# A change to a kernel

A Trainium2 kernel in raw Bass. Each change is traced through the code before it is run; then its result is given, and at the end why.

## The inputs

From the reference program:

~~~python
kernel_name = 'mk_adj_ffn_d1_adj_256_5d840a'
~~~

The reference program's inputs, by name, type and shape:

~~~text
x: float32 [4096, 256]
adj: int32 [4096, 4096]
L0_gnn_W: float32 [4, 256, 64]
L0_gnn_a: float32 [4, 128, 1]
L0_ffn_ln1_w: float32 [256]
L0_ffn_ln2_w: float32 [256]
L0_ffn_wq: float32 [256, 256]
L0_ffn_wk: float32 [128, 256]
L0_ffn_wv: float32 [128, 256]
L0_ffn_wo: float32 [256, 256]
L0_ffn_router_w: float32 [8, 256]
L0_ffn_w1: float32 [8, 682, 256]
L0_ffn_w2: float32 [8, 256, 682]
L0_ffn_w3: float32 [8, 682, 256]
~~~

## The kernel

This version passes the check below. Parts that the changes do not touch are left out, as marked.

~~~python
from contextlib import ExitStack
import numpy as np
import concourse.bass as bass
from concourse import mybir
P = 128
N = 4096
C = 256
KC = C // P
NT = N // P
CH = 512
NC = N // CH
TPC = CH // P
H = 4
D = C // H
DA = D + 1
PARTS = 3
GW = PARTS * DA
KV = 2
VW = 2 * (D + 1)
QKW = 6 * P
# ... lines 21 to 29 left out
RANK = slice(0, E)
EDGES = slice(E, E + NC)
UPTO = slice(E + NC, E + NC + E * E)
SLOT = slice(E + NC + E * E, E + NC + E * E + SLOTS)
ROW = slice(E + NC + E * E + SLOTS, E + NC + E * E + SLOTS + 1)
# ... lines 35 to 46 left out
    def sb(self, name, shape, dt=F32):
        return self.ctx.enter_context(self.nc.sbuf_tensor(name, shape, dt))
# ... lines 49 to 51 left out
    def sem(self, name):
        if not self.sems:
            self.ctx.callback(self.clear)
        self.sems.append(self.nc.alloc_semaphore(name=name))
        return self.sems[-1]
# ... lines 57 to 59 left out
class Chain:
    def __init__(self, eng, sem):
        self.eng, self.sem, self.base, self.n = eng, sem, 0, 0
    def at(self, base):
        self.base, self.n = base, 0
    def step(self, ins):
        self.n += 1
        ins.then_inc(self.sem, 1)
        self.eng.wait_ge(self.sem, self.base + self.n)
def spread(ap, axis, count):
    ap = ap.unsqueeze(axis)
    shape = list(ap.shape)
    shape[axis] = count
    return ap.to_broadcast(shape)
def inverse_root(chain, v, root, y, t, roots_out, n):
    chain.eng.wait_ge(roots_out, n)
    chain.step(chain.eng.reciprocal(y, root))
    chain.step(chain.eng.tensor_tensor(t, y, y, ALU.mult))
    chain.step(chain.eng.tensor_tensor(t, t, v, ALU.mult))
    chain.step(chain.eng.tensor_scalar(t, t, -0.5, 1.5, ALU.mult, ALU.add))
    chain.step(chain.eng.tensor_tensor(y, y, t, ALU.mult))
def graph_prepare(nc, io, keep):
    with ExitStack() as ctx:
        m = Pool(nc, ctx)
        x = m.sb("gp_x", [P, NT, C])
        w = m.sb("gp_w", [P, KC, C + 2 * H])
        w_t = m.sb("gp_wt", [D, H, C])
        a_t = m.sb("gp_a", [D, 2 * H])
        ident = m.sb("gp_ident", [P, P])
        mean_of = m.sb("gp_ones", [P, P])
        st = m.sb("gp_stats", [P, NT, 6])
        mu = m.sb("gp_mu", [P, NT])
        var = m.sb("gp_var", [P, NT])
        tmp = m.sb("gp_tmp", [P, NT])
        root = m.sb("gp_root", [P, NT])
        rstd = m.sb("gp_rstd", [P, NT])
        xn = m.sb("gp_xn", [P, 2, C])
        xt = m.sb("gp_xt", [P, 2, KC, P])
        wh = m.sb("gp_wh", [P, NT, H, DA])
        rows = m.sb("gp_rows", [H, N])
        cm = m.sb("gp_cmax", [P, H])
        ca = m.sb("gp_call", [P, H])
        s2, s1 = keep.s2, keep.s1
        e2 = m.sb("gp_e2", [P, NT, H])
        f2 = m.sb("gp_f2", [P, NT, H])
        d2 = m.sb("gp_d2", [P, NT, H])
# ... lines 106 to 117 stand in the diff
        set_up = m.sem("gp_set_up")
        stats_done = m.sem("gp_stats_done")
        var_done = m.sem("gp_var_done")
        root_done = m.sem("gp_root_done")
        xn_done = m.sem("gp_xn_done")
        xn_turned = m.sem("gp_xn_turned")
        xt_kept = m.sem("gp_xt_kept")
        wh_done = m.sem("gp_wh_done")
        rows_done = m.sem("gp_rows_done")
        wh_kept = m.sem("gp_wh_kept")
        rows_kept = m.sem("gp_rows_kept")
        scores_kept = m.sem("gp_scores_kept")
        summed = m.sem("gp_summed")
        mean_kept = m.sem("gp_mean_kept")
        max_done = m.sem("gp_max_done")
        all_max = m.sem("gp_all_max")
        exps_in = m.sem("gp_exps_in")
        exps_done = m.sem("gp_exps_done")
        val_done = m.sem("gp_val_done")
        hi_done = m.sem("gp_hi_done")
        rest_done = m.sem("gp_rest_done")
        mid_done = m.sem("gp_mid_done")
# ... lines 140 to 150 stand in the diff
            sp.dma_start(ident[:], io["ident"]).then_inc(loaded, 16)
            sp.dma_start(mean_of[:], io["mean_of"]).then_inc(loaded, 16)
            sp.wait_ge(rows_kept, NT)
            sp.dma_start(io["s1_rows"], rows[:]).then_inc(stored, 16)
            sp.wait_ge(stored, 16)
        @block.tensor
        def _(pe):
            pe.wait_ge(loaded, 16 * LOADS)
            for k in range(KC):
                for h in range(H):
                    for s in range(2):
                        col = k * 2 * H + (1 - s) * H + h
                        last = pe.matmul(ps_m[:, col:col + 1], w_t[:, h, k * P:(k + 1) * P],
# ... lines 164 to 187 stand in the diff
            last.then_inc(summed, 1)
        @block.scalar
# ... lines 190 to 200 stand in the diff
                    act.activation(s2[:, bass.ds(i * 2 + b, 1), :], ps_w[b][:, C:C + H].unsqueeze(1), ACT.Copy)
# ... lines 202 to 249 stand in the diff
            dve.tensor_reduce(cm[:], s2[:].rearrange("p t h -> p h t"), AX.X, ALU.max).then_inc(max_done, 1)
            dve.wait_ge(all_max, 1)
            dve.tensor_tensor(d2[:], s2[:], spread(ca[:], 1, NT), ALU.subtract).then_inc(exps_in, 1)
            chain.step(dve.tensor_tensor(u[:], s1[:], spread(ca[:], 1, NT), ALU.add))
# ... lines 254 to 278 stand in the diff
    chain.step(dve.tensor_scalar(mu[:], mu[:], 0.5, None, ALU.mult))
    chain.step(dve.tensor_tensor(tmp[:], st[:, :, 1], st[:, :, 4], ALU.subtract))
    chain.step(dve.tensor_tensor(tmp[:], tmp[:], tmp[:], ALU.mult))
    chain.step(dve.tensor_tensor(var[:], st[:, :, 2], st[:, :, 5], ALU.add))
    chain.step(dve.tensor_scalar(var[:], var[:], 1.0 / C, None, ALU.mult))
    chain.step(dve.scalar_tensor_tensor(var[:], tmp[:], 0.25, var[:], ALU.mult, ALU.add))
    if raw_var is not None:
        chain.step(dve.tensor_copy(raw_var[:], var[:]))
    dve.tensor_scalar(var[:], var[:], 1e-5, None, ALU.add).then_inc(var_done, 1)
def graph_attention(nc, io, keep):
    QJ = N // 4
    NP2 = NT // 2
    STEPS = H * NP2
    MASKS = 4
    AHEAD = TPC
    with ExitStack() as ctx:
        m = Pool(nc, ctx)
        nat = m.sb("ga_nat", [P, 4, TPC, QJ], BF16)
        no_edge = m.sb("ga_no_edge", [P, NT, CH], BF16)
        identb = m.sb("ga_identb", [P, P], BF16)
        s1b = m.sb("ga_s1b", [P, H, CH])
        sign = m.sb("ga_sign", [P, 2, 2, CH], BF16)
        pos = m.sb("ga_pos", [P, MASKS, 2, CH], BF16)
        neg = m.sb("ga_neg", [P, MASKS, 2, CH], BF16)
        out = m.sb("ga_out", [P, TPC, C])
        xr = m.sb("ga_xr", [P, TPC, C])
        te = m.sb("ga_te", [P, TPC, DA])
        tf = m.sb("ga_tf", [P, TPC, DA])
        lone = m.sb("ga_lone", [P, TPC, 1])
        den = m.sb("ga_den", [P, TPC, 1])
        acc = [m.bank(f"ga_acc{b}", F32, TPC) for b in range(2)]
        ps_t = [acc[1][:, b * 512:(b + 1) * 512].bitcast(BF16) for b in range(AHEAD)]
        cast_in = m.sem("ga_cast_in")
        adj_in = [m.sem(f"ga_adj_in{q}") for q in range(4)]
        rows_in = [m.sem(f"ga_rows_in{h}") for h in range(H)]
        x_in = m.sem("ga_x_in")
        turned = m.sem("ga_turned")
# ... lines 316 to 325 left out
        COUNTED = TAIL - 1
        TAIL_AT = NP2 - TAIL
        @block.gpsimd
        def _(pool):
            pool.dma_start(identb[:], io["ident"]).then_inc(cast_in, 16)
            for q in range(4):
                pool.dma_start(nat[:, q], io["adj"][0:CH, q * QJ:(q + 1) * QJ].rearrange("(t p) j -> p t j", p=P)).then_inc(adj_in[q], 16)
            with pool.Fori(1, NC) as c:
                for q in range(4):
                    pool.wait_ge(turned, c * NP2 + ((q + 1) * (NP2 // 4) - NP2))
                    src = io["adj"][bass.ds(c * CH, CH), q * QJ:(q + 1) * QJ].rearrange("(t p) j -> p t j", p=P)
                    pool.dma_start(nat[:, q], src).then_inc(adj_in[q], 16)
        @block.sync
        def _(sp):
            def load_rows(c, h):
                sp.dma_start(s1b[:, h, :], io["s1_rows"][h, bass.ds(c * CH, CH)].partition_broadcast(P)).then_inc(rows_in[h], 16)
            def load_x(c):
                sp.dma_start(xr[:], io["x"][bass.ds(c * CH, CH), :].rearrange("(t p) f -> p t f", p=P)).then_inc(x_in, 16)
            def store(c):
                sp.wait_ge(steps, c * (H * COUNTED) + H * COUNTED)
                sp.dma_start(io["x1"][bass.ds(c * CH, CH), :].rearrange("(t p) f -> p t f", p=P), out[:]).then_inc(stored, 16)
# ... lines 347 to 349 left out
            with sp.Fori(0, NC - 1) as c:
# ... lines 351 to 358 left out
        def _(pe):
            pe.wait_ge(cast_in, 16)
            with pe.Fori(0, NC) as c:
                def turn(n):
                    q, k, b = n // (NP2 // 4), n % (NP2 // 4), n % AHEAD
                    if k == 0:
                        pe.wait_ge(adj_in[q], c * 16 + 16)
                    if n >= AHEAD:
                        pe.wait_ge(no_edge_kept[n % 2], c * (NP2 // 2) + (n - AHEAD) // 2 + 1)
                    for j in range(2):
                        for it in range(TPC):
                            last = pe.transpose(ps_t[b][:, j * CH + it * P:j * CH + (it + 1) * P],
                                                nat[:, q, it, (2 * k + j) * P:(2 * k + j + 1) * P], identb[:])
                    last.then_inc(turned, 1)
                pe.wait_ge(sums_read, c * H)
                for n in range(AHEAD):
                    turn(n)
                for h in range(H):
# ... lines 377 to 381 left out
                    for n in range(NP2):
                        if h == 0 and n + AHEAD < NP2:
                            turn(n + AHEAD)
                        step = h * NP2 + n
                        for r, (mask, ready, g) in enumerate(((pos, pos_done, keep.ge), (neg, neg_done, keep.gf))):
# ... lines 387 to 395 left out
        def _(act):
            with act.Fori(0, NC) as c:
                def keep_edges(n):
# ... lines 399 to 401 left out
                    act.activation(no_edge[:, 2 * n:2 * n + 2, :], ps_t[n % AHEAD].rearrange("p (j i) -> p j i", j=2), ACT.Relu,
# ... lines 403 to 415 left out
        def _(dve):
            with dve.Fori(0, NC) as c:
                def keep_edges(n):
                    dve.wait_ge(turned, c * NP2 + (n + 1))
                    dve.tensor_scalar(no_edge[:, 2 * n:2 * n + 2, :], ps_t[n % AHEAD].rearrange("p (j i) -> p j i", j=2), 0.0, None,
                                      ALU.is_le).then_inc(no_edge_kept[1], 1)
                def tail(h, k):
# ... lines 423 to 425 left out
                    def by(f):
                        return spread(f[:, bass.ds(c * TPC, TPC), h], 2, DA)
                    cols = slice(h * D, (h + 1) * D)
                    done = h * COUNTED + (k if k < 2 else k - 1)
                    if done > 0:
                        dve.wait_ge(steps, c * (H * COUNTED) + done)
# ... lines 432 to 444 left out
                    elif k == 5:
                        ins = dve.tensor_scalar(lone[:], te[:, :, D:DA], 0.0, None, ALU.is_equal)
                    elif k == 6:
                        ins = dve.tensor_tensor(den[:], te[:, :, D:DA], lone[:], ALU.add)
# ... lines 449 to 452 left out
                    elif k == 9:
                        ins = dve.tensor_tensor(tf[:, :, 0:D], lone[:].to_broadcast([P, TPC, D]), spread(keep.mean[:, cols], 1, TPC), ALU.mult)
                    elif k == 10:
                        ins = dve.tensor_tensor(te[:, :, 0:D], te[:, :, 0:D], tf[:, :, 0:D], ALU.add)
                    elif k == 11:
                        if h == 0:
                            dve.wait_ge(x_in, c * 16 + 16)
# ... lines 460 to 496 left out
        last = pe.matmul(out, ll, rh, start=False, stop=stop and k == n - 1, skip_group_check=shared)
    return last
def project_qkv(nc, io, keep):
    with ExitStack() as ctx:
# ... lines 501 to 504 left out
        wh = m.sb("pq_wh", [P, KC, QKW + P], F32R)
        wl = m.sb("pq_wl", [P, KC, QKW + P], F32R)
        ln1 = m.sb("pq_ln1", [P, KC])
        ident = m.sb("pq_ident", [P, P])
        trig = [m.sb(f"pq_trig{b}", [P, 2, CH]) for b in range(2)]
        st = m.sb("pq_stats", [P, NT, 6])
        mu = m.sb("pq_mu", [P, NT])
# ... lines 512 to 514 left out
        rstd = m.sb("pq_rstd", [P, NT])
# ... lines 516 to 523 left out
        ps_t = [m.bank(f"pq_ps_t{k}") for k in range(KC)]
# ... lines 525 to 527 left out
        loaded = m.sem("pq_loaded")
        x1_in = [m.sem(f"pq_x1_in{q}") for q in range(4)]
        trig_in = [m.sem(f"pq_trig_in{b}") for b in range(2)]
        wh_done = m.sem("pq_wh_done")
        wl_done = m.sem("pq_wl_done")
        dve_steps = m.sem("pq_dve_steps")
        stats_done = m.sem("pq_stats_done")
# ... lines 535 to 556 left out
        LOADS = 3
        MOVES = 6
        def run(eng, chunk):
            with eng.Fori(0, NC // 2 - 1) as pair:
                for b in range(2):
                    chunk(pair * 2 + b, b, pair, False)
            for b in range(2):
                chunk(NC - 2 + b, b, NC // 2 - 1, b == 1)
        @block.sync
        def _(sp):
            def load_trig(c, b):
                sp.dma_start(trig[b][:], io["trig"][:, :, bass.ds(c * CH, CH)]).then_inc(trig_in[b], 16)
            def chunk(c, b, pair, last):
# ... lines 570 to 573 left out
                at = bass.ds(c * CH, CH)
# ... lines 575 to 582 left out
                tiles = bass.ds(c * TPC, TPC)
                for g in range(KV):
                    sp.dma_start(io["va"][g, :, tiles, :], va[:, tiles, g, :].bitcast(F32)).then_inc(stored, 16)
            for q in range(4):
                sp.dma_start(y[:, 8 * q:8 * q + 8, :], io["x1"].rearrange("(t p) f -> p t f", p=P)[:, 8 * q:8 * q + 8, :]).then_inc(x1_in[q], 16)
                if q == 0:
                    sp.dma_start(raw[:], io["w_qkv"].rearrange("(k p) o -> p k o", p=P)).then_inc(loaded, 16)
                    sp.dma_start(ln1[:], io["ln1"]).then_inc(loaded, 16)
                    sp.dma_start(ident[:], io["ident"]).then_inc(loaded, 16)
            load_trig(0, 0)
            sp.wait_ge(ones_set, 2)
            run(sp, chunk)
# ... lines 595 to 598 left out
        def _(pool):
            pool.memset(va[:, :, :, D:DA].bitcast(F32), 1.0).then_inc(ones_set, 1)
            pool.memset(va[:, :, :, DA + D:VW].bitcast(F32), 0.0).then_inc(ones_set, 1)
            pool.wait_ge(ones_set, 2)
        @block.scalar
        def _(act):
            def high_part(c, b):
                act.wait_ge(turned, c + 1)
                for k in range(KC):
                    act.activation(hh[b][:, k, :], ps_t[k][:], ACT.Copy, scale=ln1[:, k:k + 1]).then_inc(hh_done, 1)
            def chunk(c, b, pair, last):
                act.wait_ge(moved[b], pair * (16 * MOVES))
                for j in range(3):
# ... lines 612 to 615 left out
                    act.activation(rh[b][:, j, :], ta[:, j, :], ACT.Copy).then_inc(rh_done, 1)
                act.wait_ge(v_done, c + 1)
                act.activation(va[:, bass.ds(c * TPC, TPC), :, 0:D].rearrange("p t g d -> p (t g) d"),
                               ps_v[:].rearrange("p (t g d) -> p (t g) d", g=KV, d=D), ACT.Copy).then_inc(vh_done, 1)
            act.wait_ge(loaded, 16 * LOADS)
            act.activation(wh[:], raw[:], ACT.Copy).then_inc(wh_done, 1)
# ... lines 622 to 626 left out
            run(act, chunk)
        @block.tensor
        def _(pe):
            def turn(c):
                pe.wait_ge(hn_done, c * TPC + TPC)
                for k in range(KC):
                    for it in range(TPC):
                        last = pe.transpose(ps_t[k][:, it * P:(it + 1) * P], hn[:, it, k * P:(k + 1) * P], ident[:])
                last.then_inc(turned, 1)
            def chunk(c, b, pair, last_chunk):
# ... lines 637 to 639 left out
                for j in range(3):
                    if j == 2 and not last_chunk:
                        turn(c + 1)
                    pe.wait_ge(tb_done, c * 3 + max(0, j - 1))
                    pe.wait_ge(ta_done, c * 3 + max(0, j - 1))
                    for s, ps in ((0, ps_a), (1, ps_b)):
                        col = slice((2 * j + s) * P, (2 * j + s + 1) * P)
# ... lines 647 to 655 left out
            pe.wait_ge(loaded, 16 * LOADS)
            pe.wait_ge(wh_done, 1)
# ... lines 658 to 661 left out
        def _(dve):
            chain = Chain(dve, dve_steps)
            def normalise(c):
                for it in range(TPC):
                    t = c * TPC + it
                    dve.tensor_scalar(hn[:, it:it + 1, :], y[:, bass.ds(t, 1), :], rstd[:, bass.ds(t, 1)], None, ALU.mult).then_inc(hn_done, 1)
            def low_part(c, b):
                for k in range(KC):
                    dve.wait_ge(hh_done, c * KC + (k + 1))
                    dve.scalar_tensor_tensor(hl[b][:, k, :], ps_t[k][:], ln1[:, k:k + 1], hh[b][:, k, :].bitcast(F32), ALU.mult,
                                             ALU.subtract).then_inc(hl_done, 1)
            def chunk(c, b, pair, last):
# ... lines 674 to 676 left out
                dve.wait_ge(trig_in[b], pair * 16 + 16)
                dve.wait_ge(moved[b], pair * (16 * MOVES))
                for j in range(3):
# ... lines 680 to 690 left out
                    dve.tensor_tensor(rl[b][:, j, :], ta[:, j, :], rh[b][:, j, :].bitcast(F32), ALU.subtract).then_inc(rl_done, 1)
                dve.wait_ge(vh_done, c + 1)
                vt = va[:, bass.ds(c * TPC, TPC), :, :].rearrange("p t g d -> p (t g) d")
                dve.tensor_tensor(vt[:, :, DA:DA + D], ps_v[:].rearrange("p (t g d) -> p (t g) d", g=KV, d=D),
                                  vt[:, :, 0:D].bitcast(F32), ALU.subtract).then_inc(vl_done, 1)
            dve.wait_ge(loaded, 16 * LOADS)
            dve.wait_ge(wh_done, 1)
            dve.tensor_tensor(wl[:], raw[:], wh[:].bitcast(F32), ALU.subtract).then_inc(wl_done, 1)
            for t in range(NT):
                if t % 8 == 0:
                    dve.wait_ge(x1_in[t // 8], 16)
                dve.bn_stats(st[:, t, :], y[:, t, :]).then_inc(stats_done, 1)
            dve.wait_ge(stats_done, NT)
# ... lines 704 to 708 left out
            with dve.Fori(0, NT // 4) as i:
                for b in range(4):
                    t = i * 4 + b
                    dve.tensor_scalar(y[:, bass.ds(t, 1), :], y[:, bass.ds(t, 1), :], mu[:, bass.ds(t, 1)], rstd[:, bass.ds(t, 1)],
                                      ALU.subtract, ALU.mult).then_inc(y_done, 1)
# ... lines 714 to 718 left out
def sequence_attention(nc, io, keep):
    with ExitStack() as ctx:
        m = Pool(nc, ctx)
        identb = m.sb("sa_identb", [P, P], BF16)
        ident = m.sb("sa_ident", [P, P])
# ... lines 724 to 790 left out
        def _(sp):
            sp.dma_start(ident[:], io["ident"]).then_inc(const_in, 16)
            sp.wait_ge(zeros_set, 1)
            with sp.Fori(0, KV) as g:
                for n, (c, b) in enumerate(ROUNDS):
# ... lines 796 to 798 left out
                    if n in BLANKED_AT:
                        at = g * (SLOTS * CH // KV) + BLANKED_AT.index(n) * BLANK
                        sp.dma_start(io["sorted_rows"][bass.ds(at, BLANK), :].rearrange("(p r) f -> p (r f)", p=P), zeros[:]).then_inc(blanked, 16)
# ... lines 802 to 805 left out
        def _(pool):
            pool.memset(onesf[:], 1.0).then_inc(ones_set, 1)
            pool.memset(zeros[:], 0.0).then_inc(zeros_set, 1)
            for tile, name in ((identb, "ident"), (late_k, "late_k"), (late_q, "late_q")):
                pool.dma_start(tile[:], io[name]).then_inc(cast_in, 16)
            with pool.Fori(0, KV) as g:
                rows = bass.ds(g * D, D)
                pool.wait_ge(p_used, g * SECOND)
                def load_kv(tiles, done):
                    at = slice(tiles.start * P, tiles.stop * P)
                    pool.dma_start(ks[0:D, at], io["k_high"][rows, at]).then_inc(done, 16)
                    pool.dma_start(ks[D:P, at], io["k_low"][rows, at]).then_inc(done, 16)
                    pool.dma_start(kb[0:D, at], io["k_high"][rows, at]).then_inc(done, 16)
                    pool.dma_start(va[:, tiles], io["va"][bass.ds(g, 1), :, tiles, :].rearrange("g p t d -> (g p) t d")).then_inc(done, 16)
# ... lines 820 to 910 left out
        def _(act):
            act.wait_ge(ones_set, 1)
            act.activation(ones[:], onesf[:, 0:DA], ACT.Copy).then_inc(ones_set, 1)
# ... lines 914 to 917 left out
            with act.Fori(0, KV) as g:
                def keep_shift(n):
                    act.wait_ge(spread_done, g * R + (n + 1))
                    act.wait_ge(p_used, g * SECOND + (second_before[n - 2] if n >= 3 else 0))
                    act.activation(qb[n % 3][D:DA, :], ps_m[D:DA, :], ACT.Copy).then_inc(shift_done, 1)
                def keep_sums(n):
                    act.wait_ge(p_used, g * SECOND + second_before[n + 1])
                    act.wait_ge(y_turned, g * R + n)
                    act.activation(ysb[:], ps_y[0:DA, :], ACT.Copy).then_inc(y_kept, 1)
# ... lines 927 to 930 left out
                def high_part(n, i):
# ... lines 932 to 934 left out
                    act.activation(ph[step % 3][:, lo:CH], ps_s[step % 3][:, lo:CH], ACT.Copy).then_inc(ph_done, 1)
# ... lines 936 to 946 left out
        def _(dve):
            dve.wait_ge(const_in, 16)
            with dve.Fori(0, KV) as g:
# ... lines 950 to 955 left out
                def shift(n):
# ... lines 957 to 962 left out
                    for it in range(TPC):
                        dve.tensor_scalar(dg[:, it, :], ident[:], m4[n % 2][:, it:it + 1], -1.0, ALU.mult, ALU.mult).then_inc(diag_done, 1)
                def finish(n):
                    dve.wait_ge(y_turned, g * R + (n + 1))
                    px = ps_x[:, 0:TPC * DA].rearrange("p (t d) -> p t d", d=DA)
                    dve.reciprocal(rec[:].unsqueeze(2), px[:, :, D:DA]).then_inc(rec_done, 1)
                    dve.wait_ge(rec_done, g * R + (n + 1))
                    dve.wait_ge(stored[n % 2], g * (8 * R) + 16 * (n // 2))
                    dve.tensor_tensor(yo[n % 2][:], px[:, :, 0:D], spread(rec[:], 2, D), ALU.mult).then_inc(y_done, 1)
                maxima(0, range(len(first[0])))
                shift(0)
                for n in range(R):
                    for i, (kt, lo) in enumerate(second[n]):
                        step = second_before[n] + i
                        dve.wait_ge(ph_done, g * SECOND + (step + 1))
                        dve.tensor_tensor(pl[step % 3][:, lo:CH], ps_s[step % 3][:, lo:CH], ph[step % 3][:, lo:CH].bitcast(F32),
                                          ALU.subtract).then_inc(pl_done, 1)
# ... lines 980 to 986 left out
def join_and_route(nc, io, keep):
    with ExitStack() as ctx:
        m = Pool(nc, ctx)
        y = keep.y
        ident = m.sb("jr_ident", [P, P])
# ... lines 992 to 999 left out
        before = m.sb("jr_before", [P, P], BF16)
# ... lines 1001 to 1030 left out
        ps_t = [[m.bank(f"jr_ps_t{b}{k}") for k in range(KC)] for b in range(2)]
# ... lines 1032 to 1034 left out
        loaded = m.sem("jr_loaded")
# ... lines 1036 to 1066 left out
        exps_done = m.sem("jr_exps_done")
# ... lines 1068 to 1070 left out
        LOADS = 5
        @block.sync
        def _(sp):
            sp.dma_start(wo[:], io["w_o"].rearrange("(k p) o -> p k o", p=P)).then_inc(loaded, 16)
            sp.dma_start(ident[:], io["ident"]).then_inc(loaded, 16)
            sp.dma_start(wr[:], io["w_r"].rearrange("(k p) o -> p k o", p=P)).then_inc(loaded, 16)
            sp.dma_start(ln2[:], io["ln2"]).then_inc(loaded, 16)
            sp.dma_start(plan[:], io["plan"]).then_inc(loaded, 16)
            with sp.Fori(0, NC // 2) as i:
                for b in range(2):
                    sp.wait_ge(ya_turned, i * 2 + b)
                    sp.dma_start(ya[b][:], io["ya"][bass.ds((i * 2 + b) * CH, CH), :].rearrange("(t p) f -> p t f", p=P)).then_inc(ya_in[b], 16)
# ... lines 1083 to 1089 left out
        def _(pool):
            pool.dma_start(before[:], io["before"]).then_inc(cast_in, 16)
            pool.memset(ones[:], 1.0).then_inc(ones_set, 1)
            for c in range(NC):
                tiles = slice(c * TPC, (c + 1) * TPC)
                pool.wait_ge(x1_in[c % 2], 16 * (c // 2 + 1))
                pool.wait_ge(hn_turned, c + 1)
                pool.tensor_tensor(y[:, tiles, :], y[:, tiles, :], ya[c % 2][:], ALU.add).then_inc(x1_added, 1)
# ... lines 1098 to 1110 left out
        def _(pe):
            pe.wait_ge(loaded, 16 * LOADS)
# ... lines 1113 to 1170 left out
        def _(act):
            act.wait_ge(loaded, 16 * LOADS)
            act.activation(woh[:], wo[:], ACT.Copy).then_inc(high_done, 1)
            act.activation(wrh[:], wr[:], ACT.Copy).then_inc(high_done, 1)
# ... lines 1175 to 1190 left out
            for c in range(NC):
# ... lines 1192 to 1201 left out
                act.activation(lt[:, b, :], ps_l[0:E, :], ACT.Copy).then_inc(lt_kept, 1)
            act.wait_ge(shifted, 1)
            act.activation(lg[:], lg[:], ACT.Exp).then_inc(exps_done, 1)
            act.wait_ge(expert_in[0], 16)
            act.activation(keep.wh[0][:], keep.raw[0][:], ACT.Copy).then_inc(expert_high, 1)
        @block.vector
        def _(dve):
            chain = Chain(dve, steps)
            dve.wait_ge(high_done, 2)
            dve.tensor_tensor(wol[:], wo[:], woh[:].bitcast(F32), ALU.subtract).then_inc(low_done, 1)
            dve.tensor_tensor(wrl[:], wr[:], wrh[:].bitcast(F32), ALU.subtract).then_inc(low_done, 1)
# ... lines 1213 to 1225 left out
            def normalise(c):
                tiles = slice(c * TPC, (c + 1) * TPC)
                dve.tensor_tensor(hn[:, tiles, :], y[:, tiles, :], spread(r2[:, tiles], 2, C), ALU.mult).then_inc(hn_done, 1)
# ... lines 1229 to 1246 left out
            dve.tensor_tensor(lg[:], lg[:], spread(one[:], 2, E), ALU.subtract).then_inc(shifted, 1)
            dve.wait_ge(exps_done, 1)
# ... lines 1249 to 1298 left out
            dve.tensor_tensor(keep.wl[0][:], keep.raw[0][:], keep.wh[0][:].bitcast(F32), ALU.subtract).then_inc(expert_low, 1)
# ... lines 1300 to 1302 left out
def experts(nc, io, keep):
    PIECE = EW // PIECES
    TURN_AT = MT - 3
    with ExitStack() as ctx:
        m = Pool(nc, ctx)
        ident = m.sb("ex_ident", [P, P])
# ... lines 1309 to 1321 left out
        loaded = m.sem("ex_loaded")
# ... lines 1323 to 1343 left out
        def run(eng, slot):
            with eng.Fori(0, SLOTS // 2) as pair:
                for b in range(2):
                    slot(pair * 2 + b, b, pair, False)
            slot(SLOTS - 1, 0, SLOTS // 2, True)
        @block.sync
        def _(sp):
            def load(s, b):
                sp.dma_start(rows[b][:], io["sorted_rows"][bass.ds(s * CH, CH), :].rearrange("(t p) f -> p t f", p=P)).then_inc(rows_in[b], 16)
            def slot(s, b, pair, last):
# ... lines 1354 to 1358 left out
                sp.dma_start(io["expert_rows"][bass.ds(s * CH, CH), :].rearrange("(t p) f -> p t f", p=P), out[b][:]).then_inc(stored[b], 16)
            sp.dma_start(ident[:], io["ident"]).then_inc(loaded, 16)
            sp.dma_start(ln2[:], io["ln2"]).then_inc(loaded, 16)
# ... lines 1362 to 1373 left out
        def _(pe):
            def turn(s, b, pair, k):
                if k == 0:
                    pe.wait_ge(rows_in[b], pair * 16 + 16)
                for it in range(TPC):
                    last = pe.transpose(ps_x[k][:, it * P:(it + 1) * P], rows[b][:, it, k * P:(k + 1) * P], ident[:])
                last.then_inc(turned, 1)
# ... lines 1381 to 1415 left out
            pe.wait_ge(loaded, 32)
# ... lines 1417 to 1422 left out
        def _(act):
            def hidden(base, mt):
# ... lines 1425 to 1430 left out
                act.activation(ph[mt % 3][0:tall(mt), :], prod[mt % 2][0:tall(mt), :], ACT.Copy).then_inc(ph_done, 1)
            def split_rows(s, b, k):
                act.wait_ge(turned, s * KC + (k + 1))
                act.activation(xh[b][:, k, :], ps_x[k][:], ACT.Copy, scale=ln2[:, k:k + 1]).then_inc(xh_done, 1)
            def slot(s, b, pair, last):
                for mt in range(MT):
                    if mt > 0:
                        hidden(s * MT, mt)
                    if mt < PIECES and not last:
                        if mt == 0:
                            act.wait_ge(used, s * MT)
                            act.wait_ge(expert_in[1 - b], pair * 16 + 16 * b)
                        at = slice(mt * PIECE, (mt + 1) * PIECE)
                        act.activation(keep.wh[1 - b][:, at], keep.raw[1 - b][:, at], ACT.Copy).then_inc(high_split, 1)
# ... lines 1445 to 1450 left out
                act.wait_ge(stored[b], pair * 16)
                act.activation(out[b][:, 0:2, :], ps_o[0][:].rearrange("p (t f) -> p t f", t=2), ACT.Copy).then_inc(out_act, 1)
            act.wait_ge(loaded, 32)
# ... lines 1454 to 1458 left out
        def _(dve):
            def hidden(base, mt):
# ... lines 1461 to 1468 left out
                dve.tensor_tensor(pl[mt % 3][0:n, :], prod[mt % 2][0:n, :], ph[mt % 3][0:n, :].bitcast(F32),
                                  ALU.subtract).then_inc(pl_done, 1)
            def split_rows(s, b, k):
                dve.wait_ge(xh_done, s * KC + (k + 1))
                dve.scalar_tensor_tensor(xl[b][:, k, :], ps_x[k][:], ln2[:, k:k + 1], xh[b][:, k, :].bitcast(F32),
                                         ALU.mult, ALU.subtract).then_inc(xl_done, 1)
            def slot(s, b, pair, last):
                for mt in range(MT):
                    if mt > 0:
                        hidden(s * MT, mt)
                    if mt < PIECES and not last:
                        at = slice(mt * PIECE, (mt + 1) * PIECE)
                        dve.wait_ge(high_split, s * PIECES + (mt + 1))
                        dve.tensor_tensor(keep.wl[1 - b][:, at], keep.raw[1 - b][:, at], keep.wh[1 - b][:, at].bitcast(F32),
                                          ALU.subtract).then_inc(low_split, 1)
# ... lines 1484 to 1489 left out
                dve.wait_ge(stored[b], pair * 16)
# ... lines 1491 to 1495 left out
def combine(nc, io, keep):
    RING = 4
    with ExitStack() as ctx:
# ... lines 1499 to 1507 left out
        def _(pool):
            for t in range(NT):
                if t >= RING:
                    pool.wait_ge(added, t - RING + 1)
                for r in range(2):
                    pool.indirect_dma_start(got[t % RING][r][:], None, io["expert_rows"],
                                            bass.IndirectOffsetOnAxis(keep.place[:, r, t:t + 1], 0)).then_inc(row_in[t % RING][r], 16)
        @block.vector
        def _(dve):
            for t in range(NT):
                for r, done in enumerate((half, added)):
# ... lines 1519 to 1521 left out
                    dve.scalar_tensor_tensor(y[:, t, :], got[t % RING][r][:], keep.share[:, r, t:t + 1], y[:, t, :],
                                             ALU.mult, ALU.add).then_inc(done, 1)
# ... lines 1524 to 1537 left out
def build(nc, io, stages=(1, 3, 5)):
    scratch(nc, io)
    if 1 in stages:
        keep = Keep()
# ... lines 1542 to 1548 left out
            keep.ge = g.sb("ge", [P, NT * H, GW], BF16)
            keep.gf = g.sb("gf", [P, NT * H, GW], BF16)
            graph_prepare(nc, io, keep)
            graph_attention(nc, io, keep)
    keep = Keep()
    with ExitStack() as ctx:
        g = Pool(nc, ctx)
        keep.y = g.sb("y", [P, NT, C])
# ... lines 1557 to 1644 left out
    io = {name: nc.dram_tensor(name, a.shape, mybir.dt.from_np(a.dtype), kind="ExternalInput").ap() for name, a in arrays.items()}
# ... lines 1646 to 1648 left out
~~~

## The check

Each version is built for the chip and then run in the instruction-level simulator with its race detector on. The run must end, and the outputs must be finite and agree with the reference within bounds. A version can fail by a data race, a semaphore race, a deadlock, NaN or inf, wrong values, a read of memory that it has not written, or a refusal by the build. The simulator fills memory that was never written with NaN and refuses most reads of bytes that still belong to an earlier tile.

## Change 1, to the kernel above

~~~diff
--- before.py
+++ after.py
@@ -106,12 +106,13 @@
         u = m.sb("gp_u", [P, NT, H])
         u2 = m.sb("gp_u2", [P, NT, H])
         um = m.sb("gp_um", [P, NT, H])
-        val = m.sb("gp_val", [P, 2, TPC * H, DA])
+        val = x[:].rearrange("p t f -> p (t f)")[:, 0:4 * TPC * H * DA].rearrange("p (n e a d) -> p n e a d", n=2, e=2, d=DA)
         ps_t = [m.bank(f"gp_ps_t{b}") for b in range(2)]
         ps_w = [m.bank(f"gp_ps_w{b}") for b in range(2)]
         ps_r = [m.bank(f"gp_ps_r{b}") for b in range(2)]
         ps_m = m.bank("gp_ps_m")
         loaded = m.sem("gp_loaded")
+        x_in = [m.sem(f"gp_x_in{q}") for q in range(4)]
         wa_done = m.sem("gp_wa_done")
         wa_kept = m.sem("gp_wa_kept")
         dve_steps = m.sem("gp_dve_steps")
@@ -140,11 +141,15 @@
         lo_done = m.sem("gp_lo_done")
         stored = m.sem("gp_stored")
         block = ctx.enter_context(nc.Block())
-        LOADS = 9
+        LOADS = 5
+        def run(eng, pair):
+            with eng.Fori(0, NT // 2 - 1) as i:
+                pair(i, False)
+            pair(NT // 2 - 1, True)
         @block.sync
         def _(sp):
             for q in range(4):
-                sp.dma_start(x[:, 8 * q:8 * q + 8, :], io["x"].rearrange("(t p) f -> p t f", p=P)[:, 8 * q:8 * q + 8, :]).then_inc(loaded, 16)
+                sp.dma_start(x[:, 8 * q:8 * q + 8, :], io["x"].rearrange("(t p) f -> p t f", p=P)[:, 8 * q:8 * q + 8, :]).then_inc(x_in[q], 16)
             sp.dma_start(w[:, :, 0:C], io["w_cat"].rearrange("(k p) o -> p k o", p=P)).then_inc(loaded, 16)
             sp.dma_start(w_t[:], io["w_t"].rearrange("h o f -> o h f")).then_inc(loaded, 16)
             sp.dma_start(a_t[:], io["a_t"]).then_inc(loaded, 16)
@@ -164,24 +169,31 @@
                                          a_t[:, 2 * h + s:2 * h + s + 1], start=True, stop=True)
             last.then_inc(wa_done, 1)
             pe.wait_ge(wa_kept, 1)
-            with pe.Fori(0, NT // 2) as i:
-                for b in range(2):
-                    pe.wait_ge(xn_done, i * 2 + (b + 1))
-                    pe.wait_ge(xt_kept, i * 2 + b)
-                    for k in range(KC):
-                        last = pe.transpose(ps_t[b][:, k * P:(k + 1) * P], xn[:, b, k * P:(k + 1) * P], ident[:])
-                    last.then_inc(xn_turned, 1)
+            def turn(b, done, kept):
+                pe.wait_ge(xn_done, done)
+                if kept is not None:
+                    pe.wait_ge(xt_kept, kept)
+                for k in range(KC):
+                    last = pe.transpose(ps_t[b][:, k * P:(k + 1) * P], xn[:, b, k * P:(k + 1) * P], ident[:])
+                last.then_inc(xn_turned, 1)
+            def pair(i, last_pair):
+                if not last_pair:
+                    for b in range(2):
+                        turn(b, i * 2 + (b + 3), i * 2 + (b + 1))
                 for b in range(2):
                     pe.wait_ge(xt_kept, i * 2 + (b + 1))
-                    pe.wait_ge(wh_kept, i * 2 + b)
-                    pe.wait_ge(scores_kept, i * 2 + b)
+                    pe.wait_ge(wh_kept, i * 2)
+                    pe.wait_ge(scores_kept, i * 2)
                     for k in range(KC):
                         last = pe.matmul(ps_w[b][:, 0:C + H * 2], xt[:, b, k, :], w[:, k, :], start=k == 0, stop=k == KC - 1)
                     last.then_inc(wh_done, 1)
-                    pe.wait_ge(rows_kept, i * 2 + b)
+                    pe.wait_ge(rows_kept, i * 2)
                     for k in range(KC):
                         last = pe.matmul(ps_r[b][0:H, 0:P], w[:, k, C + H:C + 2 * H], xt[:, b, k, :], start=k == 0, stop=k == KC - 1)
                     last.then_inc(rows_done, 1)
+            for b in range(2):
+                turn(b, b + 1, None)
+            run(pe, pair)
             pe.wait_ge(wh_kept, NT)
             for t in range(NT):
                 last = pe.matmul(ps_m[:, 0:C], mean_of[:], wh[:, t, :, 0:D], start=t == 0, stop=t == NT - 1)
@@ -190,11 +202,14 @@
         def _(act):
             act.wait_ge(var_done, 1)
             act.activation(root[:], var[:], ACT.Sqrt).then_inc(root_done, 1)
-            with act.Fori(0, NT // 2) as i:
-                for b in range(2):
-                    act.wait_ge(xn_turned, i * 2 + (b + 1))
-                    act.wait_ge(rows_done, i * 2 + b)
-                    act.activation(xt[:, b, :, :], ps_t[b][:, 0:C].rearrange("p (k n) -> p k n", k=KC), ACT.Copy).then_inc(xt_kept, 1)
+            def keep_turned(b):
+                act.activation(xt[:, b, :, :], ps_t[b][:, 0:C].rearrange("p (k n) -> p k n", k=KC), ACT.Copy).then_inc(xt_kept, 1)
+            def pair(i, last):
+                if not last:
+                    for b in range(2):
+                        act.wait_ge(xn_turned, i * 2 + (b + 3))
+                        act.wait_ge(rows_done, i * 2 + (b + 1))
+                        keep_turned(b)
                 for b in range(2):
                     act.wait_ge(wh_done, i * 2 + (b + 1))
                     act.wait_ge(wh_kept, i * 2 + (b + 1))
@@ -202,48 +217,69 @@
                     act.activation(s1[:, bass.ds(i * 2 + b, 1), :], ps_w[b][:, C + H:C + 2 * H].unsqueeze(1), ACT.Copy).then_inc(scores_kept, 1)
                     act.wait_ge(rows_done, i * 2 + (b + 1))
                     act.activation(rows[:, bass.ds((i * 2 + b) * P, P)], ps_r[b][0:H, 0:P], ACT.Copy).then_inc(rows_kept, 1)
+            for b in range(2):
+                act.wait_ge(xn_turned, b + 1)
+                keep_turned(b)
+            run(act, pair)
             act.wait_ge(exps_in, 1)
             act.activation(e2[:], d2[:], ACT.Exp).then_inc(exps_done, 1)
             act.activation(f2[:], d2[:], ACT.Exp, scale=SLOPE).then_inc(exps_done, 1)
             act.wait_ge(exps_in, 3)
             act.activation(keep.e1[:], u[:], ACT.Exp).then_inc(exps_done, 1)
             act.activation(keep.f1[:], u2[:], ACT.Exp).then_inc(exps_done, 1)
-            with act.Fori(0, NC) as i:
-                for b, g in enumerate((keep.ge, keep.gf)):
-                    gv = g[:, bass.ds(i * TPC * H, TPC * H), :]
-                    act.wait_ge(val_done, i * 2 + (b + 1))
-                    act.activation(gv[:, :, 0:DA], val[:, b], ACT.Copy).then_inc(hi_done, 1)
-                    act.wait_ge(rest_done, i * 2 + (b + 1))
-                    act.activation(gv[:, :, DA:2 * DA], val[:, b], ACT.Copy).then_inc(mid_done, 1)
+            for n in range(NC):
+                for e, g in enumerate((keep.ge, keep.gf)):
+                    gv = g[:, n * TPC * H:(n + 1) * TPC * H, :]
+                    act.wait_ge(val_done, n * 2 + (e + 1))
+                    act.activation(gv[:, :, 0:DA], val[:, n % 2, e], ACT.Copy).then_inc(hi_done, 1)
+                for e, g in enumerate((keep.ge, keep.gf)):
+                    gv = g[:, n * TPC * H:(n + 1) * TPC * H, :]
+                    act.wait_ge(rest_done, n * 2 + (e + 1))
+                    act.activation(gv[:, :, DA:2 * DA], val[:, n % 2, e], ACT.Copy).then_inc(mid_done, 1)
         @block.gpsimd
         def _(pool):
             pool.memset(wh[:, :, :, D:DA], 1.0).then_inc(set_up, 1)
             pool.wait_ge(max_done, 1)
             pool.partition_all_reduce(ca[:], cm[:], P, bass.bass_isa.ReduceOp.max).then_inc(all_max, 1)
+            pool.wait_ge(set_up, 1)
+            pool.wait_ge(wh_kept, NT)
+            pool.wait_ge(exps_done, 2)
+            for n in range(NC):
+                tiles = slice(n * TPC, (n + 1) * TPC)
+                for e, f in enumerate((e2, f2)):
+                    if n >= 2:
+                        pool.wait_ge(lo_done, 2 * (n - 2) + (e + 1))
+                    pool.tensor_tensor(val[:, n % 2, e], wh[:, tiles, :, :].rearrange("p t h d -> p (t h) d"),
+                                       spread(f[:, tiles, :].rearrange("p t h -> p (t h)"), 2, DA), ALU.mult).then_inc(val_done, 1)
         @block.vector
         def _(dve):
             chain = Chain(dve, dve_steps)
+            for n in range(NT):
+                if n % 8 == 0:
+                    dve.wait_ge(x_in[n // 8], 16)
+                dve.bn_stats(st[:, n, :], x[:, n, :]).then_inc(stats_done, 1)
             dve.wait_ge(loaded, 16 * LOADS)
             dve.wait_ge(wa_done, 1)
             dve.tensor_copy(w[:, :, C:C + 2 * H], ps_m[:, 0:KC * 2 * H].rearrange("p (k c) -> p k c", k=KC)).then_inc(wa_kept, 1)
-            with dve.Fori(0, NT // 4) as i:
-                for b in range(4):
-                    dve.bn_stats(st[:, bass.ds(i * 4 + b, 1), :].rearrange("p t s -> p (t s)"),
-                                 x[:, bass.ds(i * 4 + b, 1), :].rearrange("p t s -> p (t s)")).then_inc(stats_done, 1)
             dve.wait_ge(stats_done, NT)
             layer_norm_tail(chain, st, mu, var, tmp, var_done)
             inverse_root(chain, var[:], root[:], rstd[:], tmp[:], root_done, 1)
-            with dve.Fori(0, NT // 2) as i:
+            def normalise(tile, b):
+                dve.tensor_scalar(xn[:, b:b + 1, :], x[:, bass.ds(tile, 1), :], mu[:, bass.ds(tile, 1)], rstd[:, bass.ds(tile, 1)],
+                                  ALU.subtract, ALU.mult).then_inc(xn_done, 1)
+            def pair(i, last):
+                if not last:
+                    for b in range(2):
+                        dve.wait_ge(xn_turned, i * 2 + (b + 1))
+                        normalise(i * 2 + (b + 2), b)
                 for b in range(2):
-                    t = i * 2 + b
-                    dve.wait_ge(xn_turned, t)
-                    dve.tensor_scalar(xn[:, b:b + 1, :], x[:, bass.ds(t, 1), :], mu[:, bass.ds(t, 1)], rstd[:, bass.ds(t, 1)],
-                                      ALU.subtract, ALU.mult).then_inc(xn_done, 1)
-                for b in range(2):
-                    t = i * 2 + b
-                    dve.wait_ge(wh_done, t + 1)
-                    dve.tensor_copy(wh[:, bass.ds(t, 1), :, 0:D].rearrange("p t h d -> p (t h) d"),
+                    tile = i * 2 + b
+                    dve.wait_ge(wh_done, tile + 1)
+                    dve.tensor_copy(wh[:, bass.ds(tile, 1), :, 0:D].rearrange("p t h d -> p (t h) d"),
                                     ps_w[b][:, 0:C].rearrange("p (h d) -> p h d", h=H)).then_inc(wh_kept, 1)
+            for b in range(2):
+                normalise(b, b)
+            run(dve, pair)
             dve.wait_ge(summed, 1)
             dve.tensor_copy(keep.mean[:], ps_m[:, 0:C]).then_inc(mean_kept, 1)
             dve.wait_ge(scores_kept, NT)
@@ -254,25 +290,15 @@
             chain.step(dve.scalar_tensor_tensor(um[:], u[:], SLOPE, u[:], ALU.mult, ALU.max))
             chain.step(dve.scalar_tensor_tensor(u2[:], u[:], SLOPE, um[:], ALU.mult, ALU.subtract))
             dve.tensor_tensor(u[:], u[:], um[:], ALU.subtract).then_inc(exps_in, 2)
-            dve.wait_ge(exps_done, 2)
-            dve.wait_ge(set_up, 1)
-            with dve.Fori(0, NC) as i:
-                whv = wh[:, bass.ds(i * TPC, TPC), :, :].rearrange("p t h d -> p (t h) d")
-                for b, s in enumerate((e2, f2)):
-                    dve.wait_ge(lo_done, i * 2)
-                    dve.tensor_tensor(val[:, b], whv,
-                                      spread(s[:, bass.ds(i * TPC, TPC), :].rearrange("p t h -> p (t h)"), 2, DA),
-                                      ALU.mult).then_inc(val_done, 1)
-                for b, g in enumerate((keep.ge, keep.gf)):
-                    gv = g[:, bass.ds(i * TPC * H, TPC * H), :]
-                    dve.wait_ge(val_done, i * 2 + 2)
-                    dve.wait_ge(hi_done, i * 2 + (b + 1))
-                    dve.tensor_tensor(val[:, b], val[:, b], gv[:, :, 0:DA], ALU.subtract).then_inc(rest_done, 1)
-                for b, g in enumerate((keep.ge, keep.gf)):
-                    gv = g[:, bass.ds(i * TPC * H, TPC * H), :]
-                    dve.wait_ge(rest_done, i * 2 + 2)
-                    dve.wait_ge(mid_done, i * 2 + (b + 1))
-                    dve.tensor_tensor(gv[:, :, 2 * DA:3 * DA], val[:, b], gv[:, :, DA:2 * DA], ALU.subtract).then_inc(lo_done, 1)
+            for n in range(NC):
+                for e, g in enumerate((keep.ge, keep.gf)):
+                    gv = g[:, n * TPC * H:(n + 1) * TPC * H, :]
+                    dve.wait_ge(hi_done, n * 2 + (e + 1))
+                    dve.tensor_tensor(val[:, n % 2, e], val[:, n % 2, e], gv[:, :, 0:DA], ALU.subtract).then_inc(rest_done, 1)
+                for e, g in enumerate((keep.ge, keep.gf)):
+                    gv = g[:, n * TPC * H:(n + 1) * TPC * H, :]
+                    dve.wait_ge(mid_done, n * 2 + (e + 1))
+                    dve.tensor_tensor(gv[:, :, 2 * DA:3 * DA], val[:, n % 2, e], gv[:, :, DA:2 * DA], ALU.subtract).then_inc(lo_done, 1)
 def layer_norm_tail(chain, st, mu, var, tmp, var_done, raw_var=None):
     dve = chain.eng
     chain.step(dve.tensor_tensor(mu[:], st[:, :, 1], st[:, :, 4], ALU.add))
~~~

### Trace

1. Hunks in order.
 - `val` stops being its own SBUF tensor and becomes a view of `x`, with a second generation axis `n`; four semaphores `x_in` appear.
 - `LOADS` 9 to 5; `run` peels the last of 16 pairs; the four x loads move from `loaded` to `x_in[q]`.
 - PE: `turn` is hoisted one pair ahead; touches `ps_t`, `xn`, `xt_kept`, and the waits before writing `ps_w`, `ps_r`.
 - ACT: `keep_turned` likewise runs ahead, writing `xt`; the split loop is unrolled into hi pair, then mid pair.
 - Pool: makes `val` from `wh` and `e2`/`f2`, with waits on `set_up`, `wh_kept`, `exps_done`, `lo_done`.
 - DVE: `bn_stats` moves first, gated by `x_in`; normalise runs one pair ahead; rest and lo are unrolled, with several waits removed.

2. Shape of the view. `x` is [128, 32, 256], so 8192 floats per partition. The slice is 4·4·4·65 = 4160 floats, inside it. With n=2, e=2, d=65 the remaining `a` is 16 = TPC·H. `val[:, n % 2, e]` is [128, 16, 65], contiguous, matching `wh[:, tiles, :, :]` merged to (t h) = 16 by 65 and `spread(f..., 2, DA)`. `gv[:, :, 0:DA]` is also [128, 16, 65]. SBUF use falls by 8320 bytes per partition.

3. Loads. Those still on `loaded` are `w`, `w_t`, `a_t`, `ident` and `mean_of`: five, so 80 equals `16 * LOADS`. PE and DVE both wait on it. Tiles 8q to 8q+7 come under `x_in[q]`; `dve.wait_ge(x_in[n // 8], 16)` stands at n = 0, 8, 16, 24. Each of these semaphores has one DMA, so 16 means the whole quarter landed, as the Trainium skill's DMA page requires. Nothing else reads `x` before DVE does. The static `st[:, n, :]`, `x[:, n, :]` are 2-D operands of 6 and 256 elements.

4. Statistics to normalise. `dve.wait_ge(stats_done, NT)` still precedes `layer_norm_tail`, and `inverse_root` ends with a chained step, so `mu` and `rstd` have landed before `normalise(0, 0)`.

5. Can the rotated pipeline stall at the start? DVE writes tiles 0 and 1, giving xn_done 2. PE `turn(0, 1, None)`, `turn(1, 2, None)` give xn_turned 2. ACT copies both: xt_kept 2. DVE pair 0 sees xn_turned 1, 2 and writes tiles 2, 3: xn_done 4. PE pair 0 turns need xn_done 3, 4 and xt_kept 1, 2: met, xn_turned 4. PE matmuls for tiles 0, 1 need xt_kept 1, 2 and counts of 0: met, wh_done 2, rows_done 2. ACT pair 0 needs xn_turned 3, 4 and rows_done 1, 2: met, xt_kept 4. DVE copies to wh_kept 2; ACT then raises scores_kept and rows_kept to 2. The first trip runs.

6. Middle trip, i = 7. ACT wants rows_done 15 and 16 before it drains scores of tiles 14 and 15. Could PE be waiting on those drains in turn? Tile 15's matmuls wait for wh_kept, scores_kept and rows_kept 14, all from pair 6. That is what changing `i * 2 + b` to `i * 2` permits; no cycle. DVE's normalise for tiles 16, 17 waits for xn_turned 15, 16, which PE issued in pair 6.

7. Does the loosened count allow an overwrite? `ps_w[1]` for tile 15 last held tile 13; count 14 covers tiles 0 to 13. `ps_w[0]` for tile 14 last held tile 12, also covered. The same counts serve `ps_r`. So no PE write shares a bank with a live ACT or DVE read. DVE and ACT on one `ps_w` bank remain ordered by `act.wait_ge(wh_kept, i * 2 + (b + 1))`.

8. `xn[b]`, `ps_t[b]` and `xt[b]` reuse. Tile 16 into `xn[0]` waits xn_turned 15, tile 14's transpose. Its transpose into `ps_t[0]` waits xt_kept 15, tile 14's copy. Its copy into `xt[0]` waits rows_done 15, the second matmul group reading tile 14. Each count names the exact previous user.

9. Last trip. The loop covers i = 0..14; at i = 14 tiles 30, 31 are prepared (xn_done 31, 32; xn_turned 31, 32). `pair(15, True)` skips preparation and consumes 30 and 31, with xt_kept 31, 32 and counts of 30. Final counts are 32 for `wh_kept`, `rows_kept` and `scores_kept`, matching the NT waits. Only the inc between the two printed score activations' surroundings sits partly in an omitted line; the s1 line shows one `scores_kept` per tile.

10. Does Pool write `val` over `x` while `x` is still read? The last reader is normalise of tile 31. Its xn_done 32 is awaited by PE, whose transpose leads through xt_kept 32 to wh_done 32, which DVE awaits before wh_kept 32; Pool has `pool.wait_ge(wh_kept, NT)`. The `bn_stats` reads precede by `stats_done`, and the DMA writes by `x_in`. The alias is ordered.

11. Pool's operands: `wh` columns 0..63 by wh_kept 32, column 64 by its own memset and `pool.wait_ge(set_up, 1)`, which answers the skill's warning about consecutive Pool instructions. `e2` and `f2` are the first two `exps_done` increments; e1/f1 come only as third and fourth on the same ACT queue. All are fp32 in SBUF, and Pool touches no PSUM. Its earlier all-reduce needs only DVE's `max_done`, and DVE then needs `all_max`; Pool's later waits come after it, so no cycle forms.

12. Slots of `val`. n = 0, 1 are free. n = 2, e = 0 waits lo_done 1: DVE's lo of n = 0, e = 0. n = 7, e = 1 waits 12, which is n = 5, e = 1. That lo itself waited mid_done, so ACT's second read is over as well.

13. Removed DVE waits: `val_done`, `rest_done`, `exps_done`, `set_up`, and `lo_done`, which Pool now takes (step 12). Does DVE's rest see Pool's data? It waits hi_done 2n+e+1, and ACT's hi waited val_done 2n+e+1. Does lo see rest's in-place result? It waits mid_done 2n+e+1, and ACT's mid waited rest_done 2n+e+1. Same-engine read-after-write is carried through ACT's semaphore. `e2`, `f2` and the ones column are no longer read by DVE, so the `exps_done` and `set_up` waits have moved to Pool with their reads.

14. Unrolled trips: ACT n = 0 issues hi 1, hi 2, mid 1, mid 2; DVE rest 1 and 2 need hi 1 and 2; lo needs mid. At n = 7 all counts end at 16. Every semaphore here has one incrementing engine. ge gets hi, mid, lo in columns 0, 65, 130 of 195, as before, so the arithmetic of the split is unchanged.

15. Weighing: no stall, overwrite or miscount was found. The riskiest new access is Pool's first write of `val` over `x`, closed by `pool.wait_ge(wh_kept, NT)`; next is lo's read of rest's result, closed by `dve.wait_ge(mid_done, n * 2 + (e + 1))`. The forecast is a pass, with the residual doubt in how the builder takes the sliced, regrouped view.

Verdict before the run: it passes the check (chance of passing: 91 in 100).

### Result

The version passed the check.

## Why change 1 passed

A near version deadlocked:

~~~text
DeadlockException: Deadlock detected!
simulate(): machine quiescent with 25 timeline(s) still parked — deadlock:
  Core 0: PE waits for ACT, ACT waits for PE.
  The program has branches, so an instruction said to be still to come may never run.
  Core 0: PE is stuck at I-124 (Matmult, kernel.py:188): gp_scores_kept (Sem119) is 0 and must be >= 1. ACT I-220 (Activation, kernel.py:217) would add 1, but comes 5 instructions after I-208, where ACT is stuck; 3 more instructions would add to it.
  Core 0: ACT is stuck at I-208 (Activation, kernel.py:206): gp_rows_done (Sem116) is 1 and must be >= 2. PE I-120 (Matmult, kernel.py:192) adds 1 on each pass of its loop, and PE is stuck i
~~~

From that version to this one:

~~~diff
--- before.py
+++ after.py
@@ -183,10 +183,10 @@
                 for b in range(2):
                     pe.wait_ge(xt_kept, i * 2 + (b + 1))
-                    pe.wait_ge(wh_kept, i * 2 + b)
-                    pe.wait_ge(scores_kept, i * 2 + b)
+                    pe.wait_ge(wh_kept, i * 2)
+                    pe.wait_ge(scores_kept, i * 2)
                     for k in range(KC):
                         last = pe.matmul(ps_w[b][:, 0:C + H * 2], xt[:, b, k, :], w[:, k, :], start=k == 0, stop=k == KC - 1)
                     last.then_inc(wh_done, 1)
-                    pe.wait_ge(rows_kept, i * 2 + b)
+                    pe.wait_ge(rows_kept, i * 2)
                     for k in range(KC):
                         last = pe.matmul(ps_r[b][0:H, 0:P], w[:, k, C + H:C + 2 * H], xt[:, b, k, :], start=k == 0, stop=k == KC - 1)
~~~

The likeliest place to break was the run-ahead between PE and ACT. ACT now takes `act.wait_ge(rows_done, i * 2 + (b + 1))` for both tiles of a pair before it copies either tile's scores out of `ps_w`. PE must therefore finish both tiles of the pair without waiting for those copies. `pe.wait_ge(scores_kept, i * 2)` allows this, because it counts only tiles of earlier pairs.

The near version waited for `i * 2 + b`. Its message shows the cycle at i = 0, b = 1: PE needs `gp_scores_kept` 1 and it is 0; ACT, which would add it, is stuck at `gp_rows_done`, which is 1 and must be 2. Only PE's second tile adds that. The `wh_kept` and `rows_kept` waits lost the same `+ b`. Of these three waits the message names only `scores_kept`; `rows_kept` would likely close the same cycle (not run), as ACT raises it after the same point.

The lower counts stay safe because the banks alternate: `ps_w[b]` and `ps_r[b]` last held the tile two earlier, and count i*2 covers it. The rule comes from the code's counts, and the message confirms the cycle.

On a chip. No chip run of this version is shown, and a pass in the simulator leaves that open.

The trace in hindsight. The forecast was right. Step 6 decided it by asking whether PE waits on the drains, and step 7 showed that count 14 covers tiles 12 and 13. Step 9 is false in "partly in an omitted line": the `s2` copy is printed, has no `then_inc`, and directly precedes the `s1` copy, which adds one `scores_kept` per tile. Steps 10 to 13 close the alias of `val` on `x` and the removed waits correctly. The pass settles step 15's doubt about the "sliced, regrouped view" for the build and the simulator.

To carry over. When a loop is rotated so that one engine waits for a whole pair before it drains the first result, check that the producer's wait for the pair's second item counts only earlier pairs, and that this count still covers the last user of the bank.
